# A change to a kernel

A Trainium2 kernel in raw Bass. Each change is traced through the code before it is run; then its result is given, and at the end why.

## The inputs

From the reference program:

~~~python
kernel_name = 'mk_recurrent_d2_jaxref_r8_fd8f37'
~~~

The reference program's inputs, by name, type and shape:

~~~text
L0_attn_x: float32 [4, 512, 512]
L0_attn_wq: float32 [512, 512]
L0_attn_wk: float32 [512, 128]
L0_attn_wv: float32 [512, 128]
L0_attn_wo: float32 [512, 512]
L0_ffn_W_gate: float32 [512, 8]
L0_ffn_b_gate: float32 [8]
L0_ffn_W_e: float32 [8, 512, 512]
L0_ffn_b_e: float32 [8, 512]
L1_attn_Lambda_ri: float32 [64, 2]
L1_attn_p_ri: float32 [64, 2]
L1_attn_q_ri: float32 [64, 2]
L1_attn_Vc_ri: float32 [64, 64, 2]
L1_attn_Ct_ri: float32 [1, 64, 2]
L1_attn_Bp: float32 [64, 1]
L1_attn_D: float32 [1]
L1_attn_log_step: float32 [1]
L1_ffn_weight: float32 [512, 512]
L1_ffn_weight_scale_inv: float32 [4, 4]
L1_ffn_bias: float32 [512]
~~~

## The kernel

This version passes the check below. Parts that the changes do not touch are left out, as marked.

~~~python
from contextlib import ExitStack
import numpy as np
import concourse.bass as bass
from concourse import mybir
from concourse.alu_op_type import AluOpType as ALU
ACT = mybir.ActivationFunctionType
AX = mybir.AxisListType
F32 = mybir.dt.float32
BF16 = mybir.dt.bfloat16
U32 = mybir.dt.uint32
F32R = mybir.dt.float32r
I32 = mybir.dt.int32
P = 128
NB, S, D = 4, 512, 512
KB = D // P
TPB = S // P
NT = NB * TPB
H, HD, KV = 32, 16, 8
R = H // KV
E, TOPK = 8, 2
NS = 64
MT = NT * TOPK + E - 1
MPB = -(-MT // NB)
# ... lines 24 to 26 left out
KVG = 2 * KV * HD + E
NQK = KB + 1
HALF = R // 2
# ... lines 30 to 40 stand in the diff
    token_tile = 0
    for kind in PLAN:
        units.append((kind, tile if kind == "x" else token_tile))
        tile, token_tile = tile + (kind == "x"), token_tile + (kind == "o")
    assert tile == MT
    work, at = {}, 0
    for b in range(NB):
        for h, counts in enumerate(QUARTERS[b]):
            for gap, n in enumerate(counts):
                work[b, h, gap] = [(*divmod(q, KB),) for q in range(at, at + n)]
                at += n
    assert at == KB * len(units)
# ... lines 53 to 69 stand in the diff
    gathered, stored, loaded = {}, {}, {}
    places = {m: (b * KV + h, slot) for (b, h, slot), tiles in TURNS.items() for m in tiles}
    for m in range(MT):
        g, slot = places[m - 2] if m > 1 else (0, 1)
        q = 2 * g + 1 if slot == 0 else 2 * (g + 1)
        loaded.setdefault(divmod(q, 2), []).append(m)
        q -= 2 if m > 3 else 1
        stored.setdefault(divmod(q, 2), []).append(m)
        gathered.setdefault((q // 2, 0) if q > 1 and q % 2 else (max(q // 2 - 1, 0), 2), []).append(m)
    return gathered, stored, loaded
GATHERED, STORED, LOADED = rows_plan()
# ... lines 81 to 87 stand in the diff
NFIRST = COLS["minus"][1]
def constants():
    c = np.zeros((P, NCONST), np.float32)
    def put(name, a):
        c[:, COLS[name][0]:COLS[name][1]] = np.asarray(a, np.float32).reshape(-1, COLS[name][1] - COLS[name][0])
    p = np.arange(P)
    put("ident", np.eye(P))
# ... lines 95 to 103 left out
    put("lower", (np.arange(E)[None, :] < np.arange(E)[:, None]).reshape(1, -1))
    put("i128", P * np.arange(NT)[None, :])
    put("tile", np.arange(MT)[None, :])
    put("i128m", P * np.arange(MT + 1)[None, :])
    put("iota", (p % KB * 32 + p // KB)[None, :])
    put("tilenum", np.arange(TOPK * NT)[None, :] % NT)
    put("part", p)
# ... lines 111 to 116 stand in the diff
    return c, dft.astype(np.float32)
def due(n):
    return not isinstance(n, int) or n > 0
# ... lines 120 to 128 left out
    def one(self):
        self.k += 1
        return 1
    def count(self):
        n = self.base + self.k
        assert n > 0
        return n if self.loop is None else (self.loop - self.start) * self.per + n
# ... lines 136 to 145 left out
def build(nc, x_d, wq_d, wk_d, wv_d, wo_d, wg_d, bg_d, we_d, be_d, lam_d, p_d, q_d, vct_d, ct_d, bp_d, dd_d,
          step_d, wft_d, sc_d, bf_d, const_d, dft_d, out_d):
    ctx = ExitStack()
    with ctx:
# ... lines 150 to 153 left out
        def sem(name):
            return ctx.enter_context(nc.semaphore(name))
        def sems(name, n):
            return [sem(f"{name}{i}") for i in range(n)]
# ... lines 158 to 162 left out
        qk_d = nc.dram_tensor("turned_parts", [NB, 2, NQK * P, S], F32).ap()
# ... lines 164 to 168 left out
        def const(name):
            return cst[:, COLS[name][0]:COLS[name][1]]
        ident = const("ident")
# ... lines 172 to 182 left out
        kt = sb("kt", [P, 2, 2, S], F32R)
# ... lines 184 to 186 left out
        number_b = sb("number_b", [P, TOPK * NT], BF16)
        d_c = sb("d_c", [P, 1])[:, :]
        roots = sb("roots", [P, 2, KB])
        slots = sb("slots", [P, TOPK, NT], U32)
        slots_i = sb("slots_i", [P, MT], U32)
        eid_i = sb("eid_i", [1, MT], I32)
# ... lines 193 to 199 stand in the diff
        def take(shape, dt=F32, restart=None):
            if restart is not None:
                used[0] = restart
            n = int(np.prod(shape[1:]))
            words = n if dt in (F32, U32, I32) else (n + 1) // 2
            a = arena[:, used[0]:used[0] + words]
            used[0] += words
            assert used[0] <= NAR, used[0]
            if dt != F32:
                a = a.bitcast(dt)
            names = "abcdef"[:len(shape) - 1]
            if len(shape) > 2:
                a = a.rearrange(f"p ({' '.join(names)}) -> p {' '.join(names)}",
                                **{m: k for m, k in zip(names, shape[1:])})
            return a
        bank = [ps(f"bank{i}", [P, D])[:, :] for i in range(6)]
# ... lines 216 to 218 left out
        def parts(name, shape, space, word):
            return nc.alloc_sbuf_tensor_at(name, shape, F32R, offset=starts[space] + 4 * word)
        a_load, a_rest = sem("a_load"), sem("a_rest")
        a_ones, a_cast = sem("a_ones"), sem("a_cast")
        a_wq, a_w = sems("a_wq", 2), sem("a_w")
        a_x = sems("a_x", TPB)
        a_stat = sems("a_stat", 2)
        a_rstd = sems("a_rstd", 2)
        a_xn = sems("a_xn", 2)
        a_store = sems("a_store", TPB)
        a_tr = sems("a_tr", 2)
        a_xt = sems("a_xt", 2)
        a_xl = sems("a_xl", 2)
        a_high, a_low = sem("a_high"), sem("a_low")
        a_q = sems("a_q", 2)
        a_kvg = sems("a_kvg", 2)
        a_rope = sems("a_rope", 2)
        a_add = sems("a_add", 2)
        a_v = sem("a_v")
        a_qt, a_qh, a_ql = sem("a_qt"), sem("a_qh"), sem("a_ql")
        a_ps = sems("a_ps", 2)
        dve_steps, pool_steps = sem("dve_steps"), sem("pool_steps")
# ... lines 241 to 285 left out
        first, second = picks[:, 0], picks[:, 1]
# ... lines 287 to 322 left out
        def sp_a(e):
# ... lines 324 to 329 left out
            e.dma_start(wkvg[:, :, 0:KV * HD], wk_d.rearrange("(k p) n -> p k n", p=P)).then_inc(a_w, 16)
            e.dma_start(wkvg[:, :, KV * HD:2 * KV * HD], wv_d.rearrange("(k p) n -> p k n", p=P)).then_inc(a_w, 16)
            e.dma_start(wkvg[:, :, 2 * KV * HD:], wg_d.rearrange("(k p) n -> p k n", p=P)).then_inc(a_w, 16)
# ... lines 333 to 336 left out
            for part in range(3):
                e.dma_start(be_f[32 * part:32 * part + E, :], be_d).then_inc(be_load, 16)
# ... lines 339 to 343 left out
            for b in range(NB):
                for u in range(TPB):
                    store_and_load(b, u, b < NB - 1)
                    if u >= 2 and b > 0:
# ... lines 348 to 354 stand in the diff
            v.memset(be3[:, :], 0.0).then_inc(dve_steps, st.one())
            e.wait_ge(a_load, 16)
            def ranks(b, piece):
                of_all = slice(b * TPB, (b + 1) * TPB)
                shape = [P, TPB, E, E]
                above, equal, rank = above_of, equal_of, rank_of
                if piece == 0:
# ... lines 362 to 370 left out
                if piece == 1:
                    e.wait_ge(dve_steps, st.count())
                    lower = const("lower").rearrange("p (e j) -> p e j", e=E).unsqueeze(1).to_broadcast(shape)
                    v.tensor_tensor(equal, equal, lower, ALU.mult).then_inc(dve_steps, st.one())
                    e.wait_ge(dve_steps, st.count())
                    v.tensor_tensor(above, above, equal, ALU.add).then_inc(dve_steps, st.one())
                if piece == 2:
                    e.wait_ge(dve_steps, st.count())
                    v.tensor_reduce(rank, above, AX.X, ALU.add).then_inc(dve_steps, st.one())
                if piece == 3:
# ... lines 381 to 385 left out
                    v.tensor_tensor(chosen_b[:, of_all, :], f, s, ALU.add).then_inc(r_chosen, 1)
# ... lines 387 to 398 left out
            def low(b, u):
# ... lines 400 to 402 left out
                v.tensor_tensor(xl[:, u % 2].rearrange("p k t -> p (k t)"), turned_x(b, u)[:, :],
                                xh[:, u % 2].rearrange("p k t -> p (k t)").bitcast(F32), ALU.subtract).then_inc(a_xl[u % 2], 1)
            def rotate(b, u, name, last=None):
# ... lines 406 to 408 left out
                for i, table in enumerate(("cos", "sin")):
                    o4 = rt[:, u % 2, i, off:off + w].rearrange("p (h c d) -> p h c d", h=heads, c=2)
                    tab = const(table)[:, u * 8:u * 8 + 8].unsqueeze(1).unsqueeze(1)
                    if last is not None and i == 1:
                        e.wait_ge(dve_steps, st.count())
                        v.tensor_tensor(o4, x4, tab.to_broadcast([P, heads, 2, 8]), ALU.mult).then_inc(last, 1)
                    else:
                        v.tensor_tensor(o4, x4, tab.to_broadcast([P, heads, 2, 8]), ALU.mult).then_inc(dve_steps, st.one())
            def gate_of(b, u):
                return v.tensor_tensor(logit[:, b * TPB + u, :], ps_kvg[u % 2][:, 2 * KV * HD:KVG], bgb, ALU.add)
            def rope(b, u):
                if due(at := 4 * (nth(b, u) - 1)):
                    e.wait_ge(a_add[u % 2], at)
                if (b, u) == LAST:
                    rotate(b, u, "k")
# ... lines 424 to 430 stand in the diff
                for n in side_jobs(b, u)[0]:
                    maxima(e, 0, 0, n)
                rotate(b, u, "k")
                if (b, u) == (1, 3):
                    e.wait_ge(s4_b, 1)
                    v.tensor_copy(right_b[:, 0], bank[5][:, 3 * P:3 * P + 2 * NS].rearrange("p (n c) -> p n c", c=2)).then_inc(s4_be, 1)
# ... lines 437 to 439 left out
            def turned_low(b, u):
                e.wait_ge(a_qh, b * TPB + u + 1)
                high, low = (qk_parts[:, u // 2, c, :, (u % 2) * P:(u % 2 + 1) * P] for c in (0, 1))
                v.tensor_tensor(low, qk_turned, high.bitcast(F32), ALU.subtract).then_inc(a_ql, 1)
# ... lines 444 to 446 left out
            def sequence(b, more):
                for u in range(TPB):
                    if u == 3:
                        turned_low(b, 0)
                    elif due(b):
# ... lines 452 to 458 stand in the diff
                    rope(b, u)
                    for n in side_jobs(b, u)[1]:
# ... lines 461 to 487 left out
            for n in (4, 5, 6):
                maxima(e, 0, 1, n)
# ... lines 490 to 499 stand in the diff
            for dst, src in ((lam_b, lam_d), (left_b[:, 0], ct_d.rearrange("o n c -> (o n) c")), (left_b[:, 1], q_d), (right_b[:, 1], p_d)):
                e.dma_start(dst, src.partition_broadcast(P)).then_inc(s4_load, 16)
# ... lines 502 to 505 left out
        def numerators(e, st, c):
# ... lines 507 to 514 left out
            v.tensor_tensor(num[:, c], num[:, c], num_t, ALU.add if c == 0 else ALU.subtract).then_inc(dve_steps, st.one())
            e.wait_ge(dve_steps, st.count())
        def dve_s4(e, st, b, h):
# ... lines 518 to 521 left out
            piece, h = divmod(at, 6)
# ... lines 523 to 530 left out
            if h == 0:
                if piece == 0:
                    e.wait_ge(s4_step, 1)
                v.tensor_copy(col[:, 0:4], tab[:, :, bass.ds(piece, 1)]).then_inc(dve_steps, st.one())
# ... lines 535 to 539 left out
                v.tensor_scalar(den_r, lam_r, col[:, 4:5], col[:, 0:1], ALU.mult, ALU.add).then_inc(dve_steps, st.one())
                v.tensor_scalar(den_a, lam_i, col[:, 3:4], None, ALU.mult).then_inc(dve_steps, st.one())
                v.tensor_scalar(den_i, lam_r, col[:, 5:6], col[:, 1:2], ALU.mult, ALU.add).then_inc(dve_steps, st.one())
# ... lines 543 to 612 left out
        def dve_tap_parts(e):
            e.wait_ge(s4_parts, 1)
            nc.vector.tensor_copy(tap_parts, bank[5]).then_inc(s4_taken, 1)
        def dve_taps(e, st):
# ... lines 617 to 619 left out
            v.tensor_copy(taps[:, P:P + D], bank[5]).then_inc(dve_steps, st.one())
            e.wait_ge(dve_steps, st.count())
            v.tensor_tensor(taps[:, P:P + 1], taps[:, P:P + 1], d_c, ALU.add).then_inc(s4_row, 1)
        def pe_s4(e):
            t = nc.tensor
            e.wait_ge(s4_bw, 1)
            t.matmul(bank[5][:, 3 * P:3 * P + 2 * NS], bp_w[0:NS, :], vct[0:NS].rearrange("p n c -> p (n c)"), start=True, stop=True).then_inc(s4_b, 1)
        def pe_taps(e, c):
# ... lines 628 to 636 left out
            if c == 1:
                e.wait_ge(s4_taken, 1)
                t.matmul(bank[5], const("sel")[:, 0:1].to_broadcast([P, P]), tap_parts, start=True, stop=True).then_inc(s4_taps, 1)
# ... lines 640 to 644 left out
        BIAS = [(0, "round"), (1, "round"), (2, "round"), (1, "rest"), (2, "rest"), (1, "round"), (2, "round"), (2, "rest"), (2, "round")]
        def bias_part(e, n):
            part, step = BIAS[n]
            rows = slice(32 * part, 32 * part + E)
# ... lines 649 to 651 left out
            if step == "round":
                nc.gpsimd.tensor_copy(be3[rows, :], be_f[rows, :]).then_inc(m_be, 1)
            else:
                nc.gpsimd.tensor_tensor(be_f[rows, :], be_f[rows, :], be3[rows, :], ALU.subtract).then_inc(m_be, 1)
            e.wait_ge(m_be, n + 1)
        def pool_a(e, st):
            g = nc.gpsimd
            e.wait_ge(a_load, 16)
            def inverse_root(b, u):
                e.wait_ge(a_stat[u % 2], nth(b, u))
                g.tensor_tensor(rstd[:, u, :], mv[:, u, 1:2], const("eps"), ALU.add).then_inc(pool_steps, st.one())
                g.tensor_tensor(shift[:, u, :], mv[:, u, 0:1], const("minus"), ALU.mult).then_inc(pool_steps, st.one())
                e.wait_ge(pool_steps, st.count())
                g.tensor_tensor(rstd[:, u, :], rstd[:, u, :], const("half"), ALU.pow).then_inc(pool_steps, st.one())
                e.wait_ge(pool_steps, st.count())
                g.tensor_tensor(shift[:, u, :], shift[:, u, :], rstd[:, u, :], ALU.mult).then_inc(a_rstd[u % 2], 1)
# ... lines 668 to 676 stand in the diff
                g.memset(vb[:, :, :, HD + 1:], 0.0).then_inc(b_init, 1)
                e.wait_ge(b_init, 4)
            def add(b, u):
# ... lines 680 to 708 left out
        def act_a(e):
# ... lines 710 to 727 left out
            def value_columns(b, u):
                e.wait_ge(a_rope[u % 2], nth(b, u))
                nc.scalar.copy(v_tok[:, b, u, :], ps_kvg[u % 2][:, KV * HD:2 * KV * HD]).then_inc(a_v, 1)
# ... lines 731 to 741 left out
            def sequence(b, more):
                for u in range(TPB):
# ... lines 744 to 760 left out
                    if (b, u) == (1, 0):
                        e.wait_ge(a_rest, 32)
                        nc.scalar.copy(tri_b[:, :], const("tri")).then_inc(a_cast, 1)
                        nc.scalar.copy(number_b[:, :], const("tilenum")).then_inc(a_cast, 1)
                    if (b, u) == (1, 1):
                        e.wait_ge(s4_load, 128)
                        nc.scalar.activation(bp_w[0:NS, :], ident[0:NS, :], ACT.Identity, bias=bp_c[0:NS, :], scale=0.0).then_inc(s4_bw, 1)
                        nc.scalar.activation(inv_step, log_step, ACT.Exp, scale=-1.0).then_inc(s4_step, 1)
                    if (b, u) == (1, 2):
                        nc.scalar.copy(sel_e[:, :, :], const("sel").unsqueeze(2).to_broadcast([P, E, P])).then_inc(a_cast, 1)
# ... lines 771 to 786 left out
            for n in range(4):
                exps(e, 0, 0, n)
            turned_high(NB - 1, 2)
            for n in range(4, 8):
                exps(e, 0, 0, n)
# ... lines 792 to 798 stand in the diff
        def pe_a(e):
            t = nc.tensor
            e.wait_ge(a_ones, 1)
            keep_awake(18, bank[7])
# ... lines 803 to 873 left out
            values(e, 0, 0, ORDER[0])
            scores(e, (8,), (0, 1), (), None)
            values(e, 0, 0, ORDER[1])
            scores(e, (9,), (0, 1), (), None)
            e.wait_ge(b_e, NJ)
            keep_awake(9, bank[2])
# ... lines 880 to 886 stand in the diff
            def tt(out, a, b, op):
                v.tensor_tensor(out, a, b, op).then_inc(dve_steps, st.one())
                e.wait_ge(dve_steps, st.count())
            def total(out, a):
                v.tensor_reduce(out, a, AX.X, ALU.add).then_inc(dve_steps, st.one())
# ... lines 892 to 898 left out
            lower = compared[:, 0:E * E].rearrange("p (e j) -> p e j", e=E)
            tt(lower, tiles_of.unsqueeze(1).to_broadcast([P, E, E]), const("lower").rearrange("p (e j) -> p e j", e=E), ALU.mult)
            total(end_b, lower)
            v.tensor_tensor(end_a, end_b, tiles_of, ALU.add).then_inc(dve_steps, st.one())
            v.scalar_tensor_tensor(out=pos, in0=end_b.unsqueeze(1).to_broadcast([P, NT, E]), scalar=float(P), in1=ahead,
                                   op0=ALU.mult, op1=ALU.add).then_inc(dve_steps, st.one())
# ... lines 905 to 907 left out
            v.tensor_copy(slots[:, :, :], slot_f).then_inc(dve_steps, st.one())
            e.wait_ge(dve_steps, st.count())
            v.tensor_scalar(slot_r, slots[:, :, :], P - 1, None, ALU.bitwise_and).then_inc(dve_steps, st.one())
# ... lines 911 to 914 left out
        def dve_tiles(e, st):
# ... lines 916 to 918 left out
            v.tensor_tensor(of_tile[:, :, 0, :], slot_q.rearrange("p k n -> p (k n)").unsqueeze(2).to_broadcast(shape),
                            const("i128m")[:, 0:MT].unsqueeze(1).to_broadcast(shape), ALU.is_equal).then_inc(dve_steps, st.one())
# ... lines 921 to 924 left out
            v.tensor_scalar(of_tile[:, :, 0, :], of_tile[:, :, 0, :], const("part"), None, ALU.mult).then_inc(r_tile, 1)
        def dve_places(e):
            shape = [P, ON_DVE, P]
            nc.vector.tensor_tensor(of_place[:, 0:ON_DVE], slot_p.rearrange("p k n -> p (k n)")[:, 0:ON_DVE].unsqueeze(2).to_broadcast(shape),
                                    const("iota").unsqueeze(1).to_broadcast(shape), ALU.is_equal).then_inc(r_place, 1)
# ... lines 930 to 937 left out
        def dve_tokens(e, st):
            v = nc.vector
            e.wait_ge(r_back, 1)
            v.tensor_scalar(eid_f, of_slot[:, MT:2 * MT], float(P), None, ALU.mult).then_inc(dve_steps, st.one())
            e.wait_ge(dve_steps, st.count())
            v.tensor_tensor(eid_f, eid_f, of_slot[:, 0:MT], ALU.add).then_inc(r_tokens, 1)
# ... lines 944 to 947 left out
        def dve_experts(e, st):
# ... lines 949 to 954 left out
            v.tensor_reduce(eid_f, cmp, AX.X, ALU.add).then_inc(dve_steps, st.one())
            e.wait_ge(dve_steps, st.count())
            v.tensor_scalar(eid_f, eid_f, float(E - 1), None, ALU.min).then_inc(dve_steps, st.one())
# ... lines 958 to 980 left out
        qt = parts("qt", [P, 2, 2, HALF, S], "arena", 0)
        take([P, 2, 2, HALF, S], restart=0)
        pt = take([P, 2, len(BLOCKS), HALF, P], restart=4352)
        vb = take([P, TPB, KV, VW])
        NG = KV
        QB = S // 32
        oe = take([P, QB, VW])
        o2 = take([P, QB, 2 * HD])
        PAIRS = NG // 2
        ot = take([P, PAIRS + 1, TPB, P])
        OT_END = used[0]
        xr = [s_tok[:, NB - 1, u] for u in (1, 2, 3)]
        xg = [take([P, D])]
# ... lines 994 to 1002 stand in the diff
        left_b = take([P, 2, NS, 2])
        right_b = take([P, 2, NS, 2])
# ... lines 1005 to 1012 left out
        sums = take([P, 2, KB, 4])
        hx = take([P, 6, KB, 2])
# ... lines 1015 to 1025 stand in the diff
        m_xt, m_y, m_ye = sem("m_xt"), sem("m_y"), sem("m_ye")
        m_x, m_xs, m_xl, m_st = sems("m_x", 3), sems("m_xs", 3), sems("m_xl", 2), sems("m_st", 2)
# ... lines 1028 to 1033 stand in the diff
        S1_BANK = (bank[0], bank[1], bank[5])
        S2_BANK = (bank[2], bank[3], bank[6])
        PROJECT_BANK = (7, 1, 6, 3)
        m_be = sem("m_be")
        def nth_of(per, b, h, k):
            return b * (NG * per) + (h * per + k)
        def next_group(b, h, n):
            return b + (h + n) // NG, (h + n) % NG
# ... lines 1042 to 1045 left out
        def load_first(e):
            e.wait_ge(b_init, 4)
            for half in range(2):
                e.wait_ge(a_ps[half], 16)
            q_rows = qk_d[0][:, 0:R * HD, :].rearrange("c (s i r) t -> c s i (r t)", s=2, r=HALF)
            k_rows = qk_d[0][:, D:D + 2 * HD, :].rearrange("c (g i) t -> c i g t", g=2)
            for s in range(2):
                for piece, (of_q, of_k) in enumerate(((0, 0), (0, 1), (1, 0))):
# ... lines 1054 to 1064 stand in the diff
                    e.wait_ge(a_xn[par], NT // 2)
            if not due(b) and h == 2:
                for u in (2, 3):
# ... lines 1068 to 1086 stand in the diff
                if due(at := nth_of(4, b, 0, 0)):
                    e.wait_ge(b_pv, at)
                e.wait_ge(a_v, (b + 1) * TPB)
                alone(e)
                g.tensor_copy(vb[:, :, :, 0:HD], v_tok[:, b].rearrange("p t (h d) -> p t h d", h=KV)).then_inc(b_v, 1)
            def select(b, h, j):
                e.wait_ge(b_e, nth_of(NJ, b, h, SELECT_AFTER[j]))
                alone(e)
                diag = pt[:, :, BLOCKS.index((j, j))]
                g.affine_select(out=diag, in_=diag, compare_op=ALU.is_ge, fill=0.0, base=0,
                                pattern=[[0, 2], [0, HALF], [1, P]], channel_multiplier=-1).then_inc(b_sel, 1)
# ... lines 1098 to 1119 left out
            def next_gather(b, h, slot):
                for m in GATHERED.get((b * NG + h, slot), ()):
                    gather(m)
            values(0)
            for b in range(NB):
                go(b)
# ... lines 1126 to 1138 stand in the diff
            queries = QUERIES_OF[kind]
            for r, q in zip(heads, queries):
                w = P * (q + 1)
                part = scores_in[:, at:at + w]
                i = v.tensor_tensor_reduce(out=part, in0=part, in1=const("mask")[:, S - w:], scale=1.0, scalar=LOWEST, op0=ALU.add, op1=ALU.max,
# ... lines 1144 to 1165 stand in the diff
                e.wait_ge(b_pv, nth_of(4, b, h, 4))
                if due(at := nth_of(1, b, h, 0)):
                    e.wait_ge(b_on, at)
                v.transpose(oe.rearrange("p q c -> p (q c)"), bank[4]).then_inc(b_o, 1)
            def normalise(b, h):
                e.wait_ge(b_o, nth_of(1, b, h, 1))
                v.reciprocal(rsum, oe[:, :, HD]).then_inc(dve_steps, st.one())
# ... lines 1173 to 1177 left out
            def pair_rows(b, i):
                e.wait_ge(b_on, nth_of(1, b, 2 * i, 2))
# ... lines 1180 to 1194 left out
                    .then_inc(m_xt, 1)
            def go(b):
                for h in range(1 if b == 0 else 0, NG):
# ... lines 1198 to 1219 stand in the diff
                    if (b, h) == (NB - 1, NG - 1):
                        dve_tap_parts(e)
# ... lines 1222 to 1235 left out
        def projected(e, b, u, from_bank=7):
            e.wait_ge(b_p, b * TPB + (u + 1))
            nc.scalar.copy(s_tok[:, b, u, :], bank[from_bank]).then_inc(b_s, 1)
        def exps(e, b, h, n):
            s, i = n % 2, n // 2
            e.wait_ge(b_s2, nth_of(NJ, b, h, n + 1))
            if due(at := nth_of(4, b, h, VALUES_OF[i] - 4)):
                e.wait_ge(b_pv, at)
            first, second = (BLOCKS.index(block) for block in PAIRED[i])
            nc.scalar.activation(pt[:, s, first:second + 1:second - first].rearrange("p c r q -> p c (r q)"),
                         s2_bank(b, h, n).rearrange("p (c x) -> p c x", c=2), ACT.Exp, scale=HD ** -0.5).then_inc(b_e, 1)
        def act_b(e):
            a = nc.scalar
            def expert_y(m):
# ... lines 1250 to 1252 left out
                a.activation(yo[:, m % 2, :], bank[7], ACT.Relu).then_inc(m_ye, 1)
            def results(b, h, *gaps):
                for kind, n in ended(b, h, *gaps):
                    if kind == "x":
                        expert_y(n)
                    else:
# ... lines 1259 to 1278 stand in the diff
                    for half in range(2):
                        e.wait_ge(a_ps[half], 16 * NB)
            for u in range(2):
                gate(e, 0, u)
        def scores(e, of_first, g1, of_second, g2):
            for n in range(max(len(of_first), len(of_second))):
                if g1 is not None and n < len(of_first):
                    scores_1(e, *g1, of_first[n])
                if g2 is not None and n < len(of_second):
# ... lines 1288 to 1302 stand in the diff
                e.wait_ge(b_m, at)
            stack = qt_first if alone_in_bank else qt[:, h // 2 % 2, h % 2]
            rows = slice(64 * s, 64 * s + ROWS)
            r, queries = None if kind == 4 else kind % 2, QUERIES_OF[kind]
            at = 0
            for x, q in enumerate(queries):
# ... lines 1309 to 1312 left out
            i.then_inc(b_s1, 1)
        def scores_2(e, b, h, n):
            t = nc.tensor
            s, i = n % 2, n // 2
            if n == 0:
                e.wait_ge(b_mr, nth_of(32, b, h, 32))
            if (b, h) == (0, 1) and n == 0:
                e.wait_ge(a_ql, NT)
                e.wait_ge(b_e, NJ)
# ... lines 1322 to 1324 left out
            rows = slice(64 * s, 64 * s + ROWS + 2)
            pair = PAIRED[i]
            queries = qt[rows, h // 2 % 2, h % 2].rearrange("p r (t q) -> p t r q", q=P)
            def keys(j):
                return kt[rows, h // 2 % 2, h % 2, j * P:(j + 1) * P]
            if pair[0][0] == pair[1][0]:
                j, q = pair[0]
                i = t.matmul(to, keys(j), queries[:, q:q + 2], start=True, stop=True)
            else:
                for x, (j, q) in enumerate(pair):
                    i = t.matmul(to[:, x * HALF * P:(x + 1) * HALF * P], keys(j), queries[:, q],
                                 start=(x == 0), stop=True, skip_group_check=True)
# ... lines 1337 to 1349 stand in the diff
                    e.wait_ge(b_v, b + 1)
            e.wait_ge(b_e, nth_of(NJ, b, h, VALUES_AFTER[j]))
            e.wait_ge(b_sel, nth_of(4, b, h, ORDER.index(j) + 1))
            at = BLOCKS.index((j, j))
            for r in range(R):
                i = nc.tensor.matmul(bank[4][VW * r:VW * (r + 1), j * P:], vb[:, j, h, :], pt[:, r // HALF, at:at + TPB - j, r % HALF, :],
                             start=(j == ORDER[0]), stop=(j == ORDER[-1]), skip_group_check=True)
            i.then_inc(b_pv, 1)
        def pe_b(e):
# ... lines 1359 to 1361 left out
            def bank_free(n):
                if n > 0:
                    kind, done = UNITS[n - 1]
                    e.wait_ge(m_ye if kind == "x" else b_s, done + 1)
            def expert(m, k):
                if k == 0:
                    if m == 0:
                        e.wait_ge(r_slot_rows, 1)
                        e.wait_ge(r_eid, 1)
                        e.wait_ge(e_load, 16 * KB * E)
# ... lines 1372 to 1380 left out
            def project(b, u, k, to=7):
                if u == 0 and k == 0:
                    e.wait_ge(b_wo, 16 * 2 * R)
# ... lines 1384 to 1387 left out
            def quarters(b, h, gap):
                for n, k in WORK[b, h, gap]:
                    kind, at = UNITS[n]
                    if k == 0:
                        bank_free(n)
                    if kind == "x":
                        expert(at, k)
                    else:
                        project(at // TPB, at % TPB, k)
            ex = {}
            def go(b):
# ... lines 1399 to 1417 stand in the diff
                    for u, k in taken[first:end]:
                        if (u, k) == (0, 0):
                            e.wait_ge(m_ye, MT)
                        if (u, k) == (1, 0):
                            e.wait_ge(b_me, NB * NG)
                        if (u, k) == (2, 0):
                            e.wait_ge(b_e, NB * NG * NJ)
                        project(b, u, k, PROJECT_BANK[u])
                e.wait_ge(b_m, NB * NG * NJ)
# ... lines 1427 to 1447 left out
        def sp_b(e):
# ... lines 1449 to 1459 left out
            def stores(b, h, *gaps):
                for kind, m in ended(b, h, *gaps):
                    if kind == "x":
                        e.wait_ge(m_ye, m + 1)
                        e.dma_start(y_t[m], yo[:, m % 2, :]).then_inc(m_st[m % 2], 16)
            def go(b):
                for h in range(NG):
# ... lines 1467 to 1477 stand in the diff
                    if (b, h) in WEIGHTS:
                        out_weights(WEIGHTS.index((b, h)))
# ... lines 1480 to 1492 left out
            def out_weights(r):
                for g in range(2):
                    at = VW * r + HD * g
                    e.dma_start(wo[at:at + HD], wo_d.rearrange("(k g r d) n -> g r d k n", g=2, r=R, d=HD)[g, r]).then_inc(b_wo, 16)
            for s in range(2):
                maximum_rows(e, 0, 0, s)
            for par in range(2):
# ... lines 1500 to 1506 stand in the diff
        c_y = w_e[:, 2:4].rearrange("p e (t k) d -> p (e t) k d", k=TOPK)
        dft = [v_tok.rearrange("p b u n -> p (b u n)").rearrange("p (k n) -> p k n", k=KB), s_tok[:, NB - 1]]
        c_xn = w_e[:, 6, 0:2]
        c_g, c_o = c_g_o[:, 0:2], c_g_o[:, 2:4]
        c_xh = parts("c_xh", [P, 2, KB, P], "arena", 0)
        c_xl = parts("c_xl", [P, 2, KB, P], "arena", 2 * D)
# ... lines 1513 to 1525 left out
        c_lo = sems("c_lo", 2)
        c_ld, c_ga = sems("c_ld", TPB), sems("c_ga", TPB)
        c_gate, c_x1, c_stat, c_root, c_r, c_n = (sems(n, 2) for n in ("c_gate", "c_x1", "c_stat", "c_root", "c_r", "c_n"))
        c_tr, c_te, c_lin, c_conv, c_pre, c_sil, c_prod, c_done = (
            sems(n, 2) for n in ("c_tr", "c_te", "c_lin", "c_conv", "c_pre", "c_sil", "c_prod", "c_done"))
        c_out = sems("c_out", TPB)
        def gate(e, b, u):
            e.wait_ge(c_ga[u], b * 32 + 32)
            nc.scalar.activation(c_y[:, u, 1, :], c_y[:, u, 0, :], ACT.Silu, scale=1.0 / TOPK).then_inc(c_gate[u % 2], 1)
        def sp_c(e):
            e.wait_ge(m_y, MT)
# ... lines 1537 to 1562 left out
        def rows(e, b, u):
            if not due(b) and not due(u):
                e.wait_ge(m_y, MT)
# ... lines 1566 to 1852 left out
~~~

## The check

Each version is built for the chip and then run in the instruction-level simulator with its race detector on. The run must end, and the outputs must be finite and agree with the reference within bounds. A version can fail by a data race, a semaphore race, a deadlock, NaN or inf, wrong values, a read of memory that it has not written, or a refusal by the build. The simulator fills memory that was never written with NaN and refuses most reads of bytes that still belong to an earlier tile.

## Change 1, to the kernel above

~~~diff
--- before.py
+++ after.py
@@ -30,11 +30,11 @@
 BLOCKS = [(j, t) for j in range(TPB) for t in range(j, TPB)]
 PAIRED = [((0, 0), (0, 1)), ((0, 2), (0, 3)), ((2, 2), (2, 3)), ((1, 1), (3, 3)), ((1, 2), (1, 3))]
 ORDER = [0, 2, 3, 1]
-GAPS = 5
+GAPS = 4
 PLAN = "x" * 12 + ("ooxoo" + "x" * 9) * 2 + "ooxoo" + "x" * 6
-SIX, EIGHT = (2, 1, 1, 1, 1), (2, 2, 1, 1, 2)
+SIX, MIDDLE, FRONT = (2, 2, 2, 0), (2, 4, 2, 0), (4, 2, 2, 0)
 NONE = (0,) * GAPS
-SIZES = [NONE, (0, 0, 0, 2, 2)] + [SIX, EIGHT] * 12 + [SIX, SIX] + [SIX, EIGHT, (2, 2, 1, 1, 0), NONE]
+SIZES = [NONE, (0, 0, 2, 2)] + [SIX, MIDDLE, SIX, FRONT] * 6 + [SIX, SIX] + [SIX, MIDDLE, SIX, NONE]
 QUARTERS = [SIZES[KV * b:KV * (b + 1)] for b in range(NB)]
 def schedule():
     units, tile = [], 0
@@ -53,17 +53,17 @@
     return units, work
 UNITS, WORK = schedule()
 def times_of(k):
-    return {UNITS[n][1]: 4 * (b * KV + h) + min(gap, 3) for (b, h, gap), quarters in WORK.items() for n, q in quarters
+    return {UNITS[n][1]: GAPS * (b * KV + h) + gap for (b, h, gap), quarters in WORK.items() for n, q in quarters
             if q == k and UNITS[n][0] == "x"}
 def ended(b, h, *gaps):
     return [UNITS[n] for gap in gaps for n, k in WORK[b, h, gap] if k == KB - 1]
 def turns():
     first, last, at = times_of(0), times_of(KB - 1), {}
     for m in range(MT):
-        t = first[m] - 2 + m if m < 2 else max(first[m] - 2, last[m - 2])
-        t += -1 if t % 2 == 0 and (m < 2 or t > last[m - 2]) else t % 2 == 0
-        assert t < first[m]
-        at.setdefault((t // (4 * KV), t // 4 % KV, t % 4 // 2), []).append(m)
+        free = last[m - 2] if m > 1 else GAPS
+        slots = [t for t in range(free, first[m]) if t % GAPS in (1, 2)]
+        t = max([t for t in slots if t < first[m] - 1] or slots)
+        at.setdefault((t // (GAPS * KV), t // GAPS % KV, t % GAPS - 1), []).append(m)
     return at
 TURNS = turns()
 def rows_plan():
@@ -81,7 +81,7 @@
 COLS = {}
 _at = 0
 for _name, _n in (("ident", P), ("half", 1), ("eps", 1), ("minus", 1), ("mask", S), ("tri", P), ("cos", TPB * 8), ("sin", TPB * 8), ("s4", 16),
-                  ("lower", E * E), ("i128", NT), ("i128m", MT + 1), ("tile", MT), ("iota", P), ("tilenum", TOPK * NT), ("part", 1), ("sel", E)):
+                  ("lower", E * E), ("i128", NT), ("i128m", MT + 1), ("tile", MT), ("iota", P), ("tilenum", TOPK * NT), ("part", 1), ("sel", E), ("less", 1)):
     COLS[_name] = (_at, _at + _n)
     _at += _n
 NCONST = _at
@@ -111,6 +111,7 @@
     put("half", -0.5)
     put("eps", EPS)
     put("minus", -1.0)
+    put("less", -1.0 * (p // 8 % 8 == 1))
     put("sel", np.arange(E)[None, :] == p[:, None] % 32)
     ang = 2 * np.pi * ((np.arange(D)[:, None] * np.arange(D)[None, :]) % D) / D
     dft = np.stack([np.cos(ang), -np.sin(ang)]) / D
@@ -193,7 +194,7 @@
         be3 = sb("be3", [P, D], BF16)
         sel_e = sb("sel_e", [P, E, P], BF16)
         inv_step = sb("inv_step", [P, 1])[:, :]
-        NAR = 18440
+        NAR = 18512
         starts["arena"] = aligned(nc.sbuf_base)
         arena = sb("arena", [P, NAR])
         used = [0]
@@ -348,7 +349,8 @@
                         store_parts(e, b - 1, u - 2)
                     if (b, u) == (NB - 2, 0):
                         load_first(e)
-            load_stacks(e, 0, 0)
+            for h in (0, 1):
+                load_stack(e, 0, h)
         def dve_a(e, st):
             v = nc.vector
             v.memset(ones_b[:, :], 1.0).then_inc(a_ones, 1)
@@ -424,7 +426,7 @@
                     gate_of(b, u).then_inc(dve_steps, st.one())
                     for piece in range(TPB):
                         ranks(b, piece)
-                    maxima_rows(e, 0, 0)
+                    maxima_rows(e, st, 0, 0)
                     rotate(b, u, "q", a_rope[u % 2])
                     return
                 rotate(b, u, "q")
@@ -452,7 +454,6 @@
                         turned_low(b - 1, u + 1)
                     ahead(b, u, more, 3, statistics)
                     if (b, u) == LAST:
-                        maxima_parts(e, st, 0, 0)
                         ranks(b - 1, u)
                     ahead(b, u, more, 1, low)
                     ahead(b, u, more, 3, moments)
@@ -490,10 +491,9 @@
             turned_low(NB - 1, 3)
             for n in range(7, NJ):
                 maxima(e, 0, 1, n)
-            maxima_parts(e, st, 0, 1)
-            maxima_rows(e, 0, 1)
+            maxima_rows(e, st, 0, 1)
             dve_experts(e, st)
-            for n in (0, 1):
+            for n in (0, 1, 2):
                 maxima(e, 0, 2, n)
             st.close()
         def act_s4_loads(e):
@@ -668,9 +668,9 @@
             def constant_columns():
                 e.wait_ge(a_rstd[0], 2)
                 e.wait_ge(a_rstd[1], 1)
-                g.memset(kt[32:64].bitcast(F32), 1.0).then_inc(b_init, 1)
+                g.memset(kt[32:64].bitcast(F32), -1.0).then_inc(b_init, 1)
                 e.wait_ge(b_init, 1)
-                g.memset(kt[96:P].bitcast(F32), 1.0).then_inc(b_init, 1)
+                g.memset(kt[96:P].bitcast(F32), -1.0).then_inc(b_init, 1)
                 e.wait_ge(b_init, 2)
                 g.memset(vb[:, :, :, HD:HD + 1], 1.0).then_inc(b_init, 1)
                 e.wait_ge(b_init, 3)
@@ -792,7 +792,6 @@
             turned_high(NB - 1, 3)
             for n in (8, 9):
                 exps(e, 0, 0, n)
-            maximum_rows(e, 0, 1, 1)
         def keep_awake(n, to):
             for _ in range(n):
                 nc.tensor.matmul(to, ones_b[:, :], ones_b[:, :].unsqueeze(1).to_broadcast([P, KB, P]), start=True, stop=True, skip_group_check=True)
@@ -880,7 +879,7 @@
             turn_maxima(e, 0, 1)
             for j in ORDER[2:]:
                 values(e, 0, 0, j)
-            scores(e, (0, 1), (0, 2), (), None)
+            scores(e, (0, 1, 2), (0, 2), (), None)
             keep_awake(6, bank[2])
         def dve_slots(e, st):
             v = nc.vector
@@ -994,9 +993,10 @@
         xgt = take([P, 2, D])
         yo = take([P, 2, D])
         row_max = take([P, R, TPB])
-        m_parts = parts("m_parts", [P, 2, 2, HALF * TPB], "arena", used[0])
-        take([P, 2, 2, HALF * TPB])
-        m_rows = take([P, P])[0:2 * 2 * HALF * TPB]
+        m_high = parts("m_high", [P, P], "arena", used[0])
+        take([P, P])
+        m_rows = parts("m_rows", [P, P], "arena", used[0])
+        take([P, P])
         rsum = take([P, QB])
         be_f = take([P, D])
         xg += [be_f]
@@ -1015,11 +1015,11 @@
         w_r, w_i, sq = (take([P, KB]) for _ in range(3))
         b_init = sem("b_init")
         b_first = sem("b_first")
-        b_ld = sems("b_ld", 2)
+        b_ld = sems("b_ld", 4)
         b_wo = sem("b_wo")
         b_v = sem("b_v")
         b_tm, b_me, b_mr = sem("b_tm"), sem("b_me"), sem("b_mr")
-        b_s1, b_m, b_mx = sem("b_s1"), sem("b_m"), sem("b_mx")
+        b_s1, b_m = sem("b_s1"), sem("b_m")
         b_s2, b_e, b_sel, b_pv = sem("b_s2"), sem("b_e"), sem("b_sel"), sem("b_pv")
         b_o, b_on, b_o2 = sem("b_o"), sem("b_on"), sem("b_o2")
         b_p, b_s = sem("b_p"), sem("b_s")
@@ -1028,6 +1028,7 @@
         NJ = len(BLOCKS)
         ROWS = 3 * HD
         NLD = 2 * 3 * 2
+        LOADS = 2 * 2 * 2
         SELECT_AFTER = [max(n for n in range(NJ) if (j, j) in PAIRED[n // 2]) + 1 for j in range(TPB)]
         VALUES_AFTER = [max(n for n in range(NJ) for t in range(j, TPB) if (j, t) in PAIRED[n // 2]) + 1 for j in range(TPB)]
         VALUES_OF = [max(ORDER.index(j) for j, _ in pair) + 1 for pair in PAIRED]
@@ -1054,11 +1055,11 @@
                     at = 64 * s + HD * piece
                     e.dma_start(kt[at:at + HD, 0].bitcast(F32), k_rows[of_k]).then_inc(b_first, 16)
                     e.dma_start(qt_first[at:at + HD].bitcast(F32).rearrange("i r t -> i (r t)"), q_rows[of_q, s]).then_inc(b_first, 16)
-        def load_stacks(e, b, h):
+        def load_stack(e, b, h):
             e.wait_ge(b_init, 4)
             for half in range(2):
                 e.wait_ge(a_ps[half], 16 * (b + 1))
-            if due(at := nth_of(NJ, b, h, -2 * NJ)):
+            if due(at := nth_of(NJ, b, h, -3 * NJ)):
                 e.wait_ge(b_s2, at)
             if not due(b) and h == 0:
                 for par in range(2):
@@ -1068,19 +1069,20 @@
                     e.wait_ge(a_store[u], 16 * NB)
                 for par in range(2):
                     e.wait_ge(a_kvg[par], NT // 2)
-            buf = h // 2 % 2
-            q_rows = qk_d[b][:, R * HD * h:R * HD * (h + 2), :].rearrange("c (g s i r) t -> c s i g (r t)", g=2, s=2, r=HALF)
-            k_rows = qk_d[b][:, D + HD * h:D + HD * (h + 2), :].rearrange("c (g i) t -> c i g t", g=2)
+            keys, queries, loaded = kt[:, h // 2 % 2, h % 2], qt[:, h // 2 % 2, h % 2], b_ld[h % 4]
+            k_rows = qk_d[b][:, D + HD * h:D + HD * (h + 1), :]
+            q_rows = qk_d[b][:, R * HD * h:R * HD * (h + 1), :].rearrange("c (s i r) t -> s c i (r t)", s=2, r=HALF)
             for s in range(2):
-                for piece, (of_q, of_k) in enumerate(((0, 0), (0, 1), (1, 0))):
-                    at = 64 * s + HD * piece
-                    if (b, h) != (0, 0):
-                        e.dma_start(kt[at:at + HD, buf].bitcast(F32), k_rows[of_k]).then_inc(b_ld[buf], 16)
-                    e.dma_start(qt[at:at + HD, buf].bitcast(F32).rearrange("i g r t -> i g (r t)"), q_rows[of_q, s]).then_inc(b_ld[buf], 16)
+                at = 64 * s
+                if b or h > 1:
+                    e.dma_start(keys[at:at + 2 * HD].bitcast(F32), k_rows).then_inc(loaded, 16)
+                    e.dma_start(keys[at + 2 * HD:at + ROWS].bitcast(F32), k_rows[0]).then_inc(loaded, 16)
+                e.dma_start(queries[at:at + HD].bitcast(F32).rearrange("i r t -> i (r t)"), q_rows[s, 0]).then_inc(loaded, 16)
+                e.dma_start(queries[at + HD:at + ROWS].bitcast(F32).rearrange("i r t -> i (r t)"), q_rows[s]).then_inc(loaded, 16)
         def maximum_rows(e, b, h, s):
             e.wait_ge(b_me, nth_of(1, b, h, 1))
             at = 64 * s + ROWS
-            e.dma_start(qt[at:at + 2, h // 2 % 2, h % 2].bitcast(F32), m_rows[8 * TPB // 2 * s:8 * TPB // 2 * (s + 1), :]).then_inc(b_mr, 16)
+            e.dma_start(qt[at:at + 2, h // 2 % 2, h % 2].bitcast(F32), m_rows[64 * s:64 * s + 2 * HALF * TPB].bitcast(F32)).then_inc(b_mr, 16)
         def pool_b(e, st):
             g = nc.gpsimd
             def values(b):
@@ -1126,13 +1128,15 @@
             st.close()
         QUERIES_OF = ((3,), (3,), (2, 0), (2, 0), (1, 1))
         LOWEST = -3.0e38
-        def first_half(n):
-            return (n + 1) % 2, n // 2
+        def first_half(b, h, n):
+            return (n + (b * NG + h < 2)) % 2, n // 2
+        def turned_at(b, h):
+            return bank[(0, 1)[h] if b * NG + h < 2 else 4][:, 0:P]
         def maxima(e, b, h, n):
             v = nc.vector
-            s, kind = first_half(n)
+            s, kind = first_half(b, h, n)
             if n == 0 and due(at := nth_of(1, b, h, 0)):
-                e.wait_ge(b_mx, at)
+                e.wait_ge(b_tm, at)
             e.wait_ge(b_s1, nth_of(NJ, b, h, n + 1))
             scores_in = s1_bank(b, h, n)
             at, heads = 0, (0, 1) if kind == 4 else (kind % 2,) * 2
@@ -1144,22 +1148,15 @@
                                            accum_out=row_max[:, HALF * s + r, q:q + 1])
                 at += w
             i.then_inc(b_m, 1)
-        def maxima_parts(e, st, b, h):
+        def maxima_rows(e, st, b, h):
             v = nc.vector
-            e.wait_ge(b_m, nth_of(NJ, b, h, NJ))
-            if due(at := nth_of(1, b, h, 0)):
-                e.wait_ge(b_tm, at)
-            e.wait_ge(dve_steps, st.count())
-            rows = row_max.rearrange("p (s r) t -> p s (r t)", s=2)
-            v.tensor_scalar(m_parts[:, :, 0], rows, -1.0, None, ALU.mult).then_inc(dve_steps, st.one())
-            e.wait_ge(dve_steps, st.count())
-            v.scalar_tensor_tensor(out=m_parts[:, :, 1], in0=rows, scalar=-1.0, in1=m_parts[:, :, 0].bitcast(F32),
-                                   op0=ALU.mult, op1=ALU.subtract).then_inc(b_mx, 1)
-        def maxima_rows(e, b, h):
             e.wait_ge(b_tm, nth_of(1, b, h, 1))
             if due(at := nth_of(32, b, h, 0)):
                 e.wait_ge(b_mr, at)
-            nc.vector.tensor_copy(m_rows, S1_BANK[nth_of(NJ, b, h, NJ + 2) % 3][0:2 * 2 * HALF * TPB, 0:P]).then_inc(b_me, 1)
+            v.tensor_copy(m_high[:, :], turned_at(b, h)).then_inc(dve_steps, st.one())
+            e.wait_ge(dve_steps, st.count())
+            v.scalar_tensor_tensor(out=m_rows[:, :], in0=m_high[:, :].bitcast(F32), scalar=const("less"), in1=turned_at(b, h),
+                                   op0=ALU.mult, op1=ALU.add).then_inc(b_me, 1)
         def dve_b(e, st):
             v = nc.vector
             def rows_of(b, h):
@@ -1198,22 +1195,21 @@
                     following = next_group(b, h, 1) if b * NG + h + 1 < NB * NG else None
                     after = next_group(b, h, 2) if b * NG + h + 2 < NB * NG else None
                     if following:
-                        for n in (2, 3, 4):
+                        for n in (3, 4, 5, 6):
                             maxima(e, *following, n)
                     done, later = next_group(b, h, -1), h > 0 and following
                     rows_of(*done)
                     if not later:
                         divided(*done)
                     if following:
-                        for n in range(5, NJ):
+                        for n in (7, 8, 9):
                             maxima(e, *following, n)
-                        maxima_parts(e, st, *following)
                     for m in TURNS.get((b, h, 0), ()):
                         expert_x(m)
                     if following:
-                        maxima_rows(e, *following)
+                        maxima_rows(e, st, *following)
                     if after:
-                        for n in (0, 1):
+                        for n in (0, 1, 2):
                             maxima(e, *after, n)
                     if later:
                         divided(*done)
@@ -1259,20 +1255,15 @@
                         projected(e, n // TPB, n % TPB)
             def go(b):
                 for h in range(1 if b == 0 else 0, NG):
-                    for n in (0, 1, 2):
+                    for n in (0, 1, 2, 3):
                         exps(e, b, h, n)
                     results(b, h, 0)
-                    for n in (3, 4, 5):
+                    for n in (4, 5, 6):
                         exps(e, b, h, n)
                     results(b, h, 1)
-                    for n in (6, 7):
+                    for n in (7, 8, 9):
                         exps(e, b, h, n)
-                    results(b, h, 2)
-                    if b * NG + h + 1 < NB * NG:
-                        maximum_rows(e, *next_group(b, h, 1), 1)
-                    for n in (8, 9):
-                        exps(e, b, h, n)
-                    results(b, h, 3, 4)
+                    results(b, h, 2, 3)
             for b in range(NB):
                 go(b)
                 if b == 0:
@@ -1288,15 +1279,14 @@
                     scores_2(e, *g2, of_second[n])
         def scores_1(e, b, h, n):
             t = nc.tensor
-            s, kind = first_half(n)
+            s, kind = first_half(b, h, n)
             alone_in_bank = (b, h) == (0, 0)
             if n == 0 and alone_in_bank:
                 e.wait_ge(b_first, 16 * NLD)
             elif n == 0:
-                buf = h // 2 % 2
-                e.wait_ge(b_ld[buf], b * (2 * 16 * NLD) + 16 * NLD * (h // 4 + 1) - (16 * NLD // 2 if buf == 0 else 0))
-            if n == 2 and due(at := nth_of(1, b, h, 0)):
-                e.wait_ge(b_me, at)
+                e.wait_ge(b_ld[h % 4], 16 * LOADS * (2 * b + h // 4 + 1) - (16 * LOADS // 2 if h % 4 < 2 else 0))
+            if n == 2 and b == 0 and h in (1, 2):
+                e.wait_ge(b_me, h)
             if (b, h) == (0, 1) and n == 0:
                 e.wait_ge(b_m, NJ)
             elif due(at := nth_of(NJ, b, h, n if alone_in_bank else n - 2)):
@@ -1337,13 +1327,17 @@
             i.then_inc(b_s2, 1)
         def turn_maxima(e, b, h):
             t = nc.tensor
-            e.wait_ge(b_mx, nth_of(1, b, h, 1))
-            t.transpose(S1_BANK[nth_of(NJ, b, h, NJ + 2) % 3][0:2 * 2 * HALF * TPB, 0:P], m_parts.rearrange("p s c x -> p (s c x)").bitcast(F32), ident)\
-                .then_inc(b_tm, 1)
+            e.wait_ge(b_m, nth_of(NJ, b, h, NJ))
+            if due(at := nth_of(1, b, h, -1)):
+                e.wait_ge(b_o, at)
+            rows = row_max.rearrange("p (s r) t -> p s (r t)", s=2).unsqueeze(2).to_broadcast([P, 2, 8, HALF * TPB])
+            t.transpose(turned_at(b, h), rows, ident).then_inc(b_tm, 1)
         def values(e, b, h, j):
             if j == 0:
                 if (b, h) == (0, 0):
                     e.wait_ge(r_slot_rows, 1)
+                if b * NG + h + 1 < NB * NG:
+                    e.wait_ge(b_me, nth_of(1, b, h, 2))
                 if due(at := nth_of(1, b, h, 0)):
                     e.wait_ge(b_o, at)
                 if h == 0:
@@ -1399,19 +1393,16 @@
                 for h in range(1 if b == 0 else 0, NG if b < NB - 1 else NG - 1):
                     following = next_group(b, h, 1)
                     after = next_group(b, h, 2) if b * NG + h + 2 < NB * NG else None
-                    scores(e, (2, 3, 4), following, (0, 1, 2), (b, h))
+                    scores(e, (3, 4, 5, 6), following, (0, 1, 2, 3), (b, h))
                     quarters(b, h, 0)
-                    scores(e, (5, 6, 7), following, (3, 4, 5), (b, h))
+                    scores(e, (7, 8, 9), following, (4, 5, 6), (b, h))
                     quarters(b, h, 1)
-                    scores(e, (8, 9), following, (6, 7), (b, h))
-                    values(e, b, h, 0)
+                    turn_maxima(e, *following)
+                    scores(e, (0, 1, 2), after, (7, 8, 9), (b, h))
                     quarters(b, h, 2)
-                    turn_maxima(e, *following)
-                    scores(e, (0, 1), after, (8, 9), (b, h))
+                    for j in ORDER:
+                        values(e, b, h, j)
                     quarters(b, h, 3)
-                    for j in ORDER[1:]:
-                        values(e, b, h, j)
-                    quarters(b, h, 4)
             def last_group(b, h):
                 taken = (0, 0), (0, 1), (0, 2), (1, 0), (1, 1), (1, 2), (2, 0), (2, 1), (2, 2), (3, 0), (3, 1), (3, 2)
                 def fill(first, end):
@@ -1467,11 +1458,12 @@
                     stores(b, h, 0, 1)
                     shuffles(b, h, 0)
                     if b * NG + h + 1 < NB * NG:
-                        maximum_rows(e, *next_group(b, h, 1), 0)
-                    if h % 2 and b * NG + h + 3 < NB * NG:
-                        load_stacks(e, *next_group(b, h, 3))
+                        for s in range(2):
+                            maximum_rows(e, *next_group(b, h, 1), s)
+                    if b * NG + h + 4 < NB * NG:
+                        load_stack(e, *next_group(b, h, 4))
                     shuffles(b, h, 1)
-                    stores(b, h, 2, 3, 4)
+                    stores(b, h, 2, 3)
                     transform(b, h)
                     if (b, h) in STORES:
                         store_parts(e, NB - 1, STORES.index((b, h)))
@@ -1500,7 +1492,8 @@
                 e.wait_ge(a_kvg[par], NT // 2)
             for x in (E - 2, E - 1):
                 load_expert(e, x)
-            load_stacks(e, 0, 2)
+            for h in (2, 3):
+                load_stack(e, 0, h)
             for b in range(NB):
                 go(b)
         w_lin, c_x, c_g_o = w_e[:, 0], w_e[:, 1], w_e[:, 7]
~~~

### Trace

1. The hunks, in order.
- Plan: `GAPS` 5→4, new `SIZES`; `times_of` and `turns` count in `GAPS`.
- Constants: column `less`, -1 where `p // 8 % 8 == 1`. `NAR` 18440→18512.
- `sp_a`: `load_stack` for h 0 and 1. `dve_a`: `maxima_parts` gone, `maxima_rows(e, st, ...)`, one more `maxima` of group 2.
- `kt` constant rows 32:64 and 96:128 become -1. `act_a`: its `maximum_rows` goes.
- `pe_a`: after `turn_maxima(e, 0, 1)`, scores (0, 1, 2) of group 2.
- Arena: `m_parts` out, `m_high` and `m_rows` [P, P] in. `b_ld` has 4 semaphores, `b_mx` is gone, `LOADS = 8`.
- `load_stacks` becomes `load_stack` per head; `maximum_rows` reads `m_rows[64*s:64*s+16]`.
- `first_half`, `turned_at` (bank 0, 1, then 4), `maxima`, `maxima_rows`, and the group loops of `dve_b` and `act_b`.
- `scores_1`: new `b_ld` and `b_me` waits. `turn_maxima`: waits `b_m`, `b_o`, transposes a broadcast of `row_max`.
- `values`: for j == 0 a new wait on `b_me`.
- `pe_b` and `sp_b` orders; the loads of heads 2 and 3.

2. Plan arithmetic. `PLAN` has 12 + 14*2 + 5 + 6 = 51 units, 12 + 20 + 1 + 6 = 39 of them "x"; MT = 32 + 7 = 39. The quarters needed are 4*51 = 204. The sizes give 0 + 4 + 6*(6+8+6+8) + 12 + 6 + 8 + 6 + 0 = 204, in 2 + 24 + 2 + 4 = 32 entries. Both asserts hold.

3. Can `turns` meet an empty `slots`? m=0: quarters at t=6 and 7, range(4, 6) gives 5. m=1: first 8, slots 5 and 6, t=6. m=2: first 10, last[0]=7, slot 9. m=3: first 13, last[1]=9, slot 10. m=4: first 14, last[2]=12, slot 13. m=5: first 17, last[3]=13, slot 14. m=6: first 20, last[4]=16, slot 18. m=7: first 21, last[5]=18, slot 18. The opening trips are fine; later trips have the same density of quarters and are not all run here.

4. Loads. `keys[at:at + 32]` is [32, 512], its source [2, 16, 512]. Equal counts with different shapes were already accepted by `maximum_rows`: [2, 2, 512] from [16, 128]. The row order c, i fills the high 16 rows and then the low 16, and `k_rows[0]` fills the next 16. The queries get `q_rows[s, 0]` and then both parts. The pieces are high*high, low*high and high*low as before: k rows (high, low, high) against q rows (high, high, low). This agrees.

5. `b_ld` counts. For h = 0 and 1 in b = 0 only queries are loaded: 2*2 DMAs = 64. The wait for (0, 1) is `16*8*(0+0+1) - 64` = 64. For (0, 4) it is 128*2 - 64 = 192 = 64 + 128. For (0, 2) it is 128, and for (1, 0) 128*3 - 64 = 320 = 64 + 128 + 128. All agree. The DMA page of the Trainium skill says an intermediate value does not tell which bytes landed; each wait here is for the full total.

6. Maxima rows. The broadcast operand is [P, 2, 8, 8], 128 columns in all: partition 64*s + 8*rep + x of the transpose holds maximum x of half s. Rows 0..7 of each half take `less` = 0 and give the maximum; rows 8..15 take -1 and give M - high(M). Against `kt` rows of -1 the sign is right. `m_rows[64*s:64*s+16]` matches `2 * HALF * TPB` = 16. `in1` is the one PSUM input, so the PSUM page's limit of one holds.

7. Bank 4. For groups 2 and up, `turned_at` is bank 4, which `values` fills. `turn_maxima` for group g waits `b_o` at `nth_of(1, b, h, -1)` = g - 1, so the transpose out of bank 4 for group g - 2 is done. `values` of group g - 1 must then come after `maxima_rows` of g has read the bank. This is what the added wait is for: `e.wait_ge(b_me, nth_of(1, b, h, 2))`, g + 2 for the values of group g. In `pe_b`, `turn_maxima(e, *following)` stands before `for j in ORDER`, so the wait can be met there.

8. Is the same wait reachable in `pe_a`? The printed lines there are, in order:
`values(e, 0, 0, ORDER[0])`, `scores(e, (8,), (0, 1), (), None)`, `values(e, 0, 0, ORDER[1])`, `scores(e, (9,), (0, 1), (), None)`, `e.wait_ge(b_e, NJ)`, `keep_awake(9, bank[2])`, `turn_maxima(e, 0, 1)`.
ORDER[0] is 0, so j == 0. The guard `b * NG + h + 1 < NB * NG` is 1 < 32, true. The wait is `nth_of(1, 0, 0, 2)` = 0 + (0 + 2) = 2, so PE waits for `b_me` >= 2.

9. Who brings `b_me` to 2? The shown increment is the last instruction of `maxima_rows`, one per call. Call (0, 0) gives 1. Call (0, 1) first does `e.wait_ge(b_tm, nth_of(1, b, h, 1))` = 2, and `b_tm` reaches 2 only by `turn_maxima(e, 0, 1)`, which PE issues after this very `values`. PE is one instruction stream and stops at its wait.

10. Could an unseen line of `pe_a` turn group 1 earlier? `turn_maxima` itself waits `b_m` >= `nth_of(10, 0, 1, 10)` = 20. The maxima of n = 8 and 9 of group 1 need `b_s1` 19 and 20, from `scores_1(0, 1, 8)` and `scores_1(0, 1, 9)`, both issued after the blocked `values`. An earlier turn would block just the same. DVE, after n = 7 of group 1, sits in `maxima` for n = 8 on `b_s1` >= 19. The cycle closes: PE waits for DVE's `b_me`, DVE for PE's `b_s1`.

11. Does the first pair escape by `turned_at`? Group 1 is turned in bank 1 and not in bank 4, so the wait protects nothing there, but the guard has no case for it. The cycle stands.

12. Remaining places. The arena swaps 32 + 128 words for 256, 96 more, while `NAR` grows by 72; the old slack lies in left-out takes, so the total cannot be formed. The parity in `first_half` flips from group 2; `maxima` and `scores_1` both use it. `maximum_rows` on SP gives 2*16 = 32 per group, as `nth_of(32, ...)` expects.

13. Weighing. The cycle of steps 8 to 10 is certain on every schedule and is met early, before any output is written. The arena space is only a possible earlier refusal, and nothing printed shows it. The forecast is that the tensor engine never gets past the first `values`, and the run ends in a deadlock.

Verdict before the run: it deadlocks (chance of passing: 3 in 100).

### Result

The version was refused by the build.

~~~text
AssertionError: matmul: the stationary operand (lhsT) lowers to [[18512, 128], [8, 2], [0, 8], [1, 8]], which must be a [K, M] pattern with exactly one free dimension (got 4 dims including the partition dim); slice or rearrange lhsT so its free dims merge (the compiler back end: "RHS AP can only have one free dimension")
  line 1828, in _: pe_a(e)
  line 856, in pe_a: sequence(b, b + 1 < NB)
  line 841, in sequence: turn_maxima(e, 0, 0)
  line 1334, in turn_maxima: t.transpose(turned_at(b, h), rows, ident).then_inc(b_tm, 1)
~~~

## Trying a fix

The message refuses the stationary operand of `t.transpose(turned_at(b, h), rows, ident)`: in `[[18512, 128], [8, 2], [0, 8], [1, 8]]`, 18512 is the arena's row, and the halves, zero-step repeats and eight maxima are three free dimensions that cannot merge. The changed `turn_maxima` broadcasts `row_max` there. The repeats must exist in memory. `m_high` has 128 columns and is idle before the turn, so DVE can fill it through an F32 view after `b_m` and the previous `b_me`. PE must await that copy, which needs `b_mx` again. Other printed stationary operands have one free dimension.

Steps 8 to 11 hold too: `values(e, 0, 0, 0)` awaits `b_me` 2 before PE supplies group 1's last scores. Group 1 turns in bank 1, so group 0 must skip that wait.

~~~diff
--- before.py
+++ after.py
@@ -455,4 +455,5 @@
                     ahead(b, u, more, 3, statistics)
                     if (b, u) == LAST:
+                        maxima_copies(e, 0, 0)
                         ranks(b - 1, u)
                     ahead(b, u, more, 1, low)
@@ -492,4 +493,5 @@
             for n in range(7, NJ):
                 maxima(e, 0, 1, n)
+            maxima_copies(e, 0, 1)
             maxima_rows(e, st, 0, 1)
             dve_experts(e, st)
@@ -1020,5 +1022,5 @@
         b_v = sem("b_v")
         b_tm, b_me, b_mr = sem("b_tm"), sem("b_me"), sem("b_mr")
-        b_s1, b_m = sem("b_s1"), sem("b_m")
+        b_s1, b_m, b_mx = sem("b_s1"), sem("b_m"), sem("b_mx")
         b_s2, b_e, b_sel, b_pv = sem("b_s2"), sem("b_e"), sem("b_sel"), sem("b_pv")
         b_o, b_on, b_o2 = sem("b_o"), sem("b_on"), sem("b_o2")
@@ -1149,4 +1151,10 @@
                 at += w
             i.then_inc(b_m, 1)
+        def maxima_copies(e, b, h):
+            e.wait_ge(b_m, nth_of(NJ, b, h, NJ))
+            if due(at := nth_of(1, b, h, 0)):
+                e.wait_ge(b_me, at)
+            rows = row_max.rearrange("p (s r) t -> p s (r t)", s=2).unsqueeze(2).to_broadcast([P, 2, 8, HALF * TPB])
+            nc.vector.tensor_copy(m_high[:, :].bitcast(F32).rearrange("p (s c x) -> p s c x", s=2, c=8), rows).then_inc(b_mx, 1)
         def maxima_rows(e, st, b, h):
             v = nc.vector
@@ -1205,4 +1213,5 @@
                         for n in (7, 8, 9):
                             maxima(e, *following, n)
+                        maxima_copies(e, *following)
                     for m in TURNS.get((b, h, 0), ()):
                         expert_x(m)
@@ -1328,14 +1337,13 @@
         def turn_maxima(e, b, h):
             t = nc.tensor
-            e.wait_ge(b_m, nth_of(NJ, b, h, NJ))
+            e.wait_ge(b_mx, nth_of(1, b, h, 1))
             if due(at := nth_of(1, b, h, -1)):
                 e.wait_ge(b_o, at)
-            rows = row_max.rearrange("p (s r) t -> p s (r t)", s=2).unsqueeze(2).to_broadcast([P, 2, 8, HALF * TPB])
-            t.transpose(turned_at(b, h), rows, ident).then_inc(b_tm, 1)
+            t.transpose(turned_at(b, h), m_high[:, :].bitcast(F32), ident).then_inc(b_tm, 1)
         def values(e, b, h, j):
             if j == 0:
                 if (b, h) == (0, 0):
                     e.wait_ge(r_slot_rows, 1)
-                if b * NG + h + 1 < NB * NG:
+                if 0 < b * NG + h < NB * NG - 1:
                     e.wait_ge(b_me, nth_of(1, b, h, 2))
                 if due(at := nth_of(1, b, h, 0)):
~~~

The transpose now reads 128 contiguous columns, and the first values no longer close a cycle. The arena total stays the same, and it was formed before the refused call. `m_high` is reused only after the turn's `b_tm` and freed by `b_me`. One more semaphore is taken. The remaining risks are an overlap of `m_high` with a left-out tile of the first phase, the unseen row loads under the new plan, and bank 4's accumulation; they leave a moderate chance. Chance of passing: 64 in 100.

The patched version passed the check.

The run confirms both repairs together: the build accepts the dense operand, and the run ends with agreeing outputs, though not on a chip. It tests neither hunk alone, so the deadlock without the new guard is traced, not run. The patch cures the fault. It gives up turning `row_max` directly: a Vector copy and `b_mx` return. The `b_tm` wait in `maxima` no longer protects a PE read of `row_max`. For groups 2 and up the printed calls of `maxima_rows` wait for the same count just before it; the first `maxima` call of group 1 stands in left-out lines.

## Why change 1 failed

A transpose computes `in.T @ identity`, so its data is the stationary operand, and the build's message gives the rule for that operand: exactly one free dimension. Two neighbouring dims of this operand merge only if the outer step equals the inner step times the inner count. Here 8 is not 0 * 8, and 0 is not 1 * 8. Before the change the operand was `m_parts.rearrange("p s c x -> p (s c x)")`, a dense run.

The second fault follows from the order of one instruction stream: a wait may not stand before the work in that stream which leads to its own increment. Group 0's `values` need no such wait, because group 1 is turned in another bank; from group 1 on, `pe_b` turns the following group first.

On a chip. The build refuses this version, so no program exists and nothing reaches a chip.

The trace in hindsight. Step 6 went wrong. It wrote out the operand as "[P, 2, 8, 8], 128 columns in all", checked which partition each column lands on and the sign, and took the view as a legal matmul operand. It never set down the steps 8, 0, 1, which the printed `unsqueeze(2).to_broadcast` gives directly.

Step 13 then ranked the deadlock first and looked only to the arena space for an earlier refusal, although operand checks are met while the program is being built, and `turn_maxima(e, 0, 0)` is traced before `values(e, 0, 0, ORDER[0])`.

The cycle of steps 8 to 11 follows from the printed lines but was not run.

To carry over. When a change feeds a broadcast or regrouped view to a transpose or as a matmul's `lhsT`, write out its [step, count] pairs and check that the free dims merge into one, before tracing semaphores.
